# A change to a kernel

A Trainium2 kernel in raw Bass. Each change is traced through the code before it is run; then its result is given, and at the end why.

## The inputs

The reference program's inputs, by name, type and shape:

~~~text
x: float32 [8, 512, 2048]
ctx_4096: float32 [8, 512, 2048]
L0_ffn_W: float32 [2048, 2048]
L0_ffn_bias: float32 [2048]
L0_ffn_A: float32 [16, 16, 2048]
L0_ffn_Bf: float32 [16, 2048, 16]
L0_ffn_coeffs: float32 [16]
L0_ffn_scales: float32 [16]
~~~

## The kernel

This version passes the check below. Parts that the changes do not touch are left out, as marked.

~~~python
from contextlib import ExitStack
import numpy as np
import concourse.bass as bass
from concourse import mybir
F32 = mybir.dt.float32
F16 = mybir.dt.float16
I32 = mybir.dt.int32
ALU = mybir.AluOpType
ACT = mybir.ActivationFunctionType
AX = mybir.AxisListType
T = 128
BATCH, L, D = 8, 512, 2048
TB = L // T
WC = 512
CH = 256
CHUNKS = D // CH
N = BATCH * CHUNKS
SUB = CH // T
XB, VB, LB = 3, 2, 5
LAG, KQ, WR = 14, 4, 3
UNFOLD_FROM = 8
PW, PREPARED = 4, 8
TOPK = int(2 * np.log(L))
KEPT2 = TOPK - 8
NEG = -3.0e38
EPS = 1e-5
ROWS = BATCH * L
TILES = ROWS // T
OT = D // T
DB = D // T
EXPERTS, RANK = 16, 16
ER = EXPERTS * RANK // T
W_SCALE = 2.0 ** 14
H_SCALE = 2.0 ** 10
LAG_SCALE = 2.0 ** 12
EXP_BITS = 0x7F800000
INV_BITS = 0x7F000000
ROOT_BITS = 0x5F3759DF
LINKS, TILE_LINKS, ROOT_LINKS = 12, 9, 14
def position_order():
    p = np.arange(T)
    return np.concatenate([p, 2 * T - 1 - p, 2 * T + p, L - 1 - p])
def lag_order():
    n = np.arange(1, T)
    return np.concatenate([[T], n, [0], 2 * T - n])
def transform_matrices():
    half = 2 * T
    at, lag = np.arange(T) + 0.5, lag_order()
# ... lines 49 to 77 left out
def lags_of(weights):
    return weights.rearrange("p (h a l) -> p h a l", h=2, a=2)
def at_least(engine, sem, value):
    if isinstance(value, int) and value <= 0:
        return
    engine.wait_ge(sem, value)
def wait_apart(nc, engine, sem, value, cell):
    at_least(engine, sem, value)
    nc.vector.memset(cell, 0.0)
# ... lines 87 to 91 left out
        at = base + 4 * i
# ... lines 93 to 104 left out
def inverse_root_of_tile(nc, dve, veps, root, sq, out, gain, link, base):
    nc.vector.tensor_scalar(root.bitcast(I32), veps.bitcast(I32), -0.5, float(ROOT_BITS), ALU.mult, ALU.add
                            ).then_inc(link, 1)
    for i in range(3):
        last = i == 2
        factor = gain if last else 1.0
        at = base + 3 * i
        dve.wait_ge(link, at + 1)
        nc.vector.tensor_scalar(sq, root, root, veps, ALU.mult, ALU.mult).then_inc(link, 1)
        dve.wait_ge(link, at + 2)
        nc.vector.tensor_scalar(sq, sq, -0.5 * factor, 1.5 * factor, ALU.mult, ALU.add).then_inc(link, 1)
        dve.wait_ge(link, at + 3)
        op = nc.vector.tensor_scalar(out if last else root, sq, root, None, ALU.mult)
        if last:
            return op
        op.then_inc(link, 1)
class Shared:
    def __init__(self, nc, ctx, x, values, consts):
        sb = lambda name, shape, dt=F32: ctx.enter_context(nc.sbuf_tensor(name, shape, dt))
        sem = lambda name: ctx.enter_context(nc.semaphore(name))
# ... lines 125 to 139 left out
    def load_x(self, sp, n):
        sp.dma_start(self.xs[n % XB][:, :, :], chunk_of(self.x, n)).then_inc(self.x_in[n % XB], 16)
    def load_v(self, sp, n):
        sp.dma_start(self.vs[n % VB][:, :, :], chunk_of(self.values, n)).then_inc(self.v_in[n % VB], 16)
        sp.dma_start(self.last[n % LB][:, :], last_row_of(self.values, n).partition_broadcast(T)
                     ).then_inc(self.last_in[n % LB], 16)
    def load_fold(self, sp):
        sp.dma_start(self.fold[:], self.consts["fold"]).then_inc(self.const_in[0], 16)
    def load_matrices(self, sp):
        for name, dst in (("inv", self.inv), ("lags", self.lags), ("ident16", self.ident16), ("out", self.outm)):
            sp.dma_start(dst[:], self.consts[name]).then_inc(self.const_in[1], 16)
def columns_of(n):
    return slice((n % CHUNKS) * CH, (n % CHUNKS + 1) * CH)
def chunk_of(dram, n):
    return dram[n // CHUNKS, :, columns_of(n)].rearrange("(k p) d -> p k d", p=T)
def parts_of(dram, n):
    return dram[n // CHUNKS, :, :, columns_of(n)].rearrange("k p d -> p k d")
def last_row_of(dram, n):
    return dram[n // CHUNKS, 3 * T, columns_of(n)]
def flow(nc, shared, x, W, A, Bf, coeffs, scales, parts, x1s, hrow, bias, whi, wlo, wscale, out):
    x_rows = x.rearrange("b l d -> (b l) d")
    stat, fold, lag_mat, inv, outm = shared.stat, shared.fold, shared.lags, shared.inv, shared.outm
    xs, vs, last = shared.xs, shared.vs, shared.last
    part_rows = parts.rearrange("b k p d -> (b k p) d")
    windows = CHUNKS * (BATCH - 1) + LAG + CHUNKS
    with ExitStack() as ctx:
        sb = lambda name, shape, dt=F32: ctx.enter_context(nc.sbuf_tensor(name, shape, dt))
        sem = lambda name: ctx.enter_context(nc.semaphore(name))
# ... lines 168 to 175 left out
        with ExitStack() as early:
            pre = lambda name, shape, dt=F32: early.enter_context(nc.sbuf_tensor(name, shape, dt))
            a_sb = pre("p_a", [T, ER, D])
            bt_sb = pre("p_bt", [T, ER, D])
            w_sb = pre("p_w", [T, PW, D])
            p_hi = [pre(f"p_hi{i}", [T, D], F16) for i in range(2)]
            p_lo = [pre(f"p_lo{i}", [T, D], F16) for i in range(2)]
            p_hi_t = [pre(f"p_hi_t{i}", [T, DB, T], F16) for i in range(2)]
            p_lo_t = pre("p_lo_t", [T, DB, T], F16)
        b_in_sb = w_sb[:, 2:4, :].rearrange("p a d -> p (a d)").rearrange("p (e i r) -> p e i r", e=EXPERTS, i=OT)
        spare = sb("f_spare", [T, D])
        row_hi = sb("f_rowhi", [T, D], F16)
        row_lo = sb("f_rowlo", [T, D], F16)
        w_hi = [sb(f"f_whi{i}", [T, TB, KQ, T], F16) for i in range(WR)]
        w_lo = [sb(f"f_wlo{i}", [T, TB, KQ, T], F16) for i in range(WR)]
        h_hi = [sb(f"f_hhi{i}", [T, KQ, L], F16) for i in range(4)]
        h_lo = [sb(f"f_hlo{i}", [T, KQ, L], F16) for i in range(4)]
        y = sb("f_y", [T, TB, WC])
        x1p = sb("f_x1p", [T, TB, WC])
        scale_sb = sb("f_scale", [T, WC])
        bias_sb = sb("f_bias", [T, WC])
        f_bn = sb("f_bn", [T, 4, 6])
        f_mv = sb("f_mv", [T, 2])
        f_veps, f_root, f_sq, f_gain, f_shift = (
            sb(f"f_{name}", [T, 1]) for name in ("veps", "root", "sq", "gain", "shift"))
        rows = [sb(f"a_rows{i}", [T, D]) for i in range(2)]
        row_sums, minus_mean, squares = (sb(f"a_{name}", [T, 2 * TB]) for name in ("row_sums", "minus_mean", "squares"))
# ... lines 203 to 236 left out
        ps = ctx.enter_context(nc.psum_tensor("a_ps", [T, 4, 2, CH], F32))
        f_ps = ctx.enter_context(nc.psum_tensor("f_ps", [T, TB, WC], F32))
# ... lines 239 to 307 left out
        delta_mm = sem("p_delta_mm")
# ... lines 309 to 328 left out
        x1_out = sem("f_x1_out")
# ... lines 330 to 333 left out
        f_link = sem("f_link")
        f_gain_done = sem("f_gain_done")
        f_shift_done = sem("f_shift_done")
        h_done = sem("f_h_done")
        hi_done = sem("f_hi_done")
        lo_done = sem("f_lo_done")
        product_mm = sem("f_product_mm")
        y_done = sem("f_y_done")
        y_added = sem("f_y_added")
        x1p_in = sem("f_x1p_in")
        scale_in = sem("f_scale_in")
        bias_in = sem("f_bias_in")
        bias_added = sem("f_bias_added")
        out_out = sem("f_out_out")
        block = ctx.enter_context(nc.Block())
        def stats_tile(w):
            if 1 <= w <= 4:
                return w - 1
            if w >= 5 and (w - 5) % CHUNKS < 4 and (w - 5) // CHUNKS < BATCH - 2:
                return TB * ((w - 5) // CHUNKS + 1) + (w - 5) % CHUNKS
            return None
        def closed_batch(w):
            if w == 5:
                return 1
            return (w - 13) // CHUNKS + 2 if w >= 13 and (w - 13) % CHUNKS == 0 and (w - 13) // CHUNKS < BATCH - 2 else None
        def rows_job(w):
            return sum(stats_tile(i) is not None or row_tile(i) is not None for i in range(w % 2, w + 1, 2))
        def row_tile(w):
            if w >= 9 and (w - 9) % CHUNKS < 4 and (w - 9) // CHUNKS < BATCH:
                return TB * ((w - 9) // CHUNKS) + (w - 9) % CHUNKS
            return None
        def product_window(w):
            b, i = divmod(w - LAG, CHUNKS)
            return (b, i) if 0 <= b < BATCH else None
        def folded_once(n):
            return UNFOLD_FROM <= n < LAG
        def turned_by_dma(n):
            at = product_window(n)
            return n < N and at is not None
        def halved_odd(n):
            return turned_by_dma(n)
        def odd_joins(n):
            return SUB * sum(halved_odd(i) for i in range(n))
        def dma_turns(n):
            return sum(turned_by_dma(i) for i in range(n))
        def finished_group(w):
            at = product_window(w - 1)
            return 4 * at[0] + at[1] // 2 if at and at[1] % 2 else None
        @block.sync
        def _(sp):
            def load_x(n):
                if n < N:
                    at_least(sp, q_mm, 2 * (n - XB + 1))
                    shared.load_x(sp, n)
# ... lines 388 to 393 left out
            def load_rows(w):
# ... lines 395 to 400 left out
                source = r if m is None else m + TB
                sp.dma_start(rows[w % 2][:, :], x_rows[source * T:(source + 1) * T, :]).then_inc(rows_in[w % 2], 16)
            def store_parts(n):
                sp.wait_ge(out_moved, n + 1)
                sp.dma_start(parts_of(parts, n), so[:, :, :]).then_inc(parts_out, 16)
            def turn_weights(n):
                at_least(sp, w0_mm, 2 * n)
                for part, written in enumerate((scaled, w_low)):
                    sp.wait_ge(written, SUB * (n + 1))
                    sp.dma_start_transpose(w_lag[:, part, :, :], w_row[:, part, :, :].rearrange("p g l -> p (g l)")
                                           ).then_inc(w_dma, 16)
            def store_x1(w, r):
                sp.wait_ge(row_added[w % 2], 16 * (r // 2 + 1))
                sp.dma_start(x1s[r * T:(r + 1) * T, :], rows[w % 2][:, :]).then_inc(x1_out, 16)
            def store_h(r):
                sp.wait_ge(hi_done, r + 1)
                sp.dma_start(hrow[0, r * T:(r + 1) * T, :], row_hi[:, :]).then_inc(h_out, 16)
                sp.wait_ge(lo_done, r + 1)
                sp.dma_start(hrow[1, r * T:(r + 1) * T, :], row_lo[:, :]).then_inc(h_out, 16)
            def unit_read(u):
                g, q = u // 4, u % 4
# ... lines 422 to 427 left out
            def load_weights(u):
                if u >= 16 * BATCH:
                    return
                unit_read(u - WR)
                o, q = u % 16 // 4, u % 4
                for dst, source in ((w_hi, whi), (w_lo, wlo)):
                    sp.dma_start(dst[u % WR][:, :, :, :].rearrange("p a k o -> p (a k o)"),
                                 source[:, o, q].rearrange("p a k o -> p (a k o)")).then_inc(w_in[u % WR], 16)
            def load_h(b, q):
                if b >= BATCH:
                    return
                unit_read(16 * (b - 1) + 12 + q)
                sp.wait_ge(h_out, 32 * TB * (b + 1))
                cols = slice(q * KQ * T, (q + 1) * KQ * T)
                for dst, part in ((h_hi, 0), (h_lo, 1)):
                    sp.dma_start_transpose(dst[q][:, :, :], hrow[part, b * L:(b + 1) * L, cols]).then_inc(h_in[q], 16)
            def load_group(g):
                if g >= 4 * BATCH:
                    return
                b, cols = g // 4, slice(g % 4 * WC, (g % 4 + 1) * WC)
                at_least(sp, y_done, TB * g)
                sp.dma_start(scale_sb[:, :], wscale[cols].partition_broadcast(T)).then_inc(scale_in, 16)
                at_least(sp, bias_added, g)
                sp.dma_start(bias_sb[:, :], bias[cols].partition_broadcast(T)).then_inc(bias_in, 16)
                at_least(sp, out_out, 16 * g)
                sp.wait_ge(x1_out, 16 * TB * (b + 1))
                sp.dma_start(x1p[:, :, :], x1s[b * L:(b + 1) * L, cols].rearrange("(i p) d -> p i d", p=T)
                             ).then_inc(x1p_in, 16)
            def store_group(g):
                b, cols = g // 4, slice(g % 4 * WC, (g % 4 + 1) * WC)
                if g == 4 * BATCH - 1:
                    for t in range(TB):
                        sp.wait_ge(y_added, TB * g + t + 1)
                        sp.dma_start(out[b, t * T:(t + 1) * T, cols], x1p[:, t, :]).then_inc(out_out, 16)
                    return
                sp.wait_ge(y_added, TB * (g + 1))
                sp.dma_start(out[b, :, cols].rearrange("(i p) d -> p i d", p=T), x1p[:, :, :]).then_inc(out_out, 16)
            def load_tile(n):
                if n >= OT:
                    return
                if n < 2:
                    sp.wait_ge(x_bn_done, TB)
                elif n < PW:
                    sp.wait_ge(b_packed, 2 * ER)
                else:
                    sp.wait_ge(p_lo_done, n - PW + 1)
                sp.dma_start(w_sb[:, n % PW, :], W[n * T:(n + 1) * T, :]).then_inc(pw_in[n % PW], 16)
            def turn_high(n):
                sp.wait_ge(p_hi_done, n + 1)
                at_least(sp, p_hi_out, 16 * (n - 1))
                sp.dma_start_transpose(p_hi_t[n % 2][:, :, :], p_hi[n % 2][:, :]).then_inc(p_hi_turned, 16)
            def turn_low(n):
                sp.wait_ge(p_lo_done, n + 1)
                at_least(sp, p_lo_out, 16 * n)
                sp.dma_start_transpose(p_lo_t[:, :, :], p_lo[n % 2][:, :]).then_inc(p_lo_turned, 16)
            def tile_of(dram, n):
                return dram[:, n // TB, :, n % TB].rearrange("p q k o -> p q (k o)")
            def store_high(n):
                sp.wait_ge(p_hi_turned, 16 * (n + 1))
                sp.dma_start(tile_of(whi, n), p_hi_t[n % 2][:, :, :].rearrange("p (q k) o -> p q (k o)", k=KQ)
                             ).then_inc(p_hi_out, 16)
            def store_low(n):
                sp.wait_ge(p_lo_turned, 16 * (n + 1))
                sp.dma_start(tile_of(wlo, n), p_lo_t[:, :, :].rearrange("p (q k) o -> p q (k o)", k=KQ)
                             ).then_inc(p_lo_out, 16)
            def load_first_rows(k, dst):
                sp.dma_start(dst, x_rows[k * T:(k + 1) * T, :]).then_inc(px_in[k], 16)
# ... lines 495 to 501 left out
            shared.load_matrices(sp)
            sp.dma_start(ident, shared.consts["ident"]).then_inc(shared.ident_in, 16)
            shared.load_v(sp, 1)
            shared.load_x(sp, 1)
            sp.dma_start(b_in_sb, Bf.rearrange("e (p i) r -> p e (i r)", i=OT)).then_inc(b_in, 16)
            per = EXPERTS // ER
            for h in range(ER):
                for vec, dst in ((coeffs, mix), (scales, mix2)):
                    part = vec[h * per:(h + 1) * per].unsqueeze(1).broadcast_to([per, RANK])
                    sp.dma_start(dst[:, h:h + 1], part.unsqueeze(2)).then_inc(mix_in, 16)
            load_x(2)
            sp.dma_start(a_sb[:, :, :], A.rearrange("(h e) r d -> (e r) h d", h=ER)).then_inc(a_in, 16)
# ... lines 514 to 519 left out
            for w in range(windows + 1):
# ... lines 521 to 528 left out
                if at:
                    load_weights(unit + 2)
                if at and at[1] == 0 and at[0] > 0:
                    for q in range(2, 4):
                        load_h(at[0], q)
                if g is not None:
                    store_group(g)
                    load_group(g + 1)
                if row_tile(w - 1) is not None:
                    store_h(row_tile(w - 1))
                if w > PREPARED:
                    load_rows(w + 1)
                if at and at[1] == 7:
                    for q in range(2):
# ... lines 543 to 551 left out
                if w == LAG - 1:
                    sp.wait_ge(p_hi_out, 16 * OT)
                    sp.wait_ge(p_lo_out, 16 * OT)
                    sp.wait_ge(scale_out, 16 * OT)
                    load_weights(0)
                    load_weights(1)
                    load_group(0)
                if turned_by_dma(w):
                    turn_weights(w)
                if at:
                    load_weights(unit + 3)
                load_v(w + 3)
                if w == LAG - 1:
                    for q in range(4):
                        load_h(0, q)
                if made:
                    store_high(2 * w - 3)
                if 1 < w <= PREPARED:
                    turn_low(2 * w - 3)
                    load_tile(2 * w - 3 + PW)
                    store_low(2 * w - 3)
                if w == PREPARED + 2:
                    turn_low(OT - 1)
                    store_low(OT - 1)
                if PREPARED + 1 <= w < PREPARED + 1 + TB:
                    for n in range(TB * (w - PREPARED - 1), TB * (w - PREPARED)):
                        sp.dma_start(wscale[n * T:(n + 1) * T].unsqueeze(1), down[:, n:n + 1]).then_inc(scale_out, 16)
                if 1 <= w <= N:
                    store_parts(w - 1)
            sp.wait_ge(out_out, 16 * (4 * BATCH - 1 + TB))
        @block.tensor
        def _(pe):
            def fold_matmul(pair, j, k, source):
                return nc.tensor.matmul(ps[:, pair, j, :], fold[:, k, :], source, start=True, stop=True)
            def fold_two(pair, j, terms):
                for i, (k, source) in enumerate(terms):
                    mm = nc.tensor.matmul(ps[:, pair, j, :], fold[:, k, :], source, start=(i == 0), stop=(i == 1))
                return mm
# ... lines 590 to 639 left out
            def turn_weights(n):
                for part, written in enumerate((scaled, w_low)):
                    turned = ps[:, part, :, :].rearrange("p j c -> p (j c)").bitcast(F16)
                    pe.wait_ge(w_low, SUB * (n + 1))
                    pe.wait_ge(written, SUB * (n + 1))
                    for i in range(SUB * TB):
                        mm = nc.tensor.transpose(turned[:, i * T:(i + 1) * T],
                                                 w_row[:, part, i // TB, i % TB * T:(i % TB + 1) * T],
                                                 shared.ident16[:, :])
                    mm.then_inc(w_turned, 1)
# ... lines 650 to 689 left out
            def product(at, i):
                if at is None:
                    return
                b, part = at
                o, k = part // 2, 8 * (part % 2) + i
                q, kq = k // KQ, k % KQ
                u = 16 * b + 4 * o + q
                if kq == 0:
                    pe.wait_ge(w_in[u % WR], 32 * (u // WR + 1))
                    if o == 0:
                        pe.wait_ge(h_in[q], 32 * (b + 1))
                for t in range(TB):
                    if k == 0:
                        at_least(pe, y_done, 16 * b + 4 * o + t - 3)
                    rows_t = slice(t * T, (t + 1) * T)
                    nc.tensor.matmul(f_ps[:, t, :], h_hi[q][:, kq, rows_t], w_hi[u % WR][:, :, kq, :],
                                     start=(k == 0), stop=False)
                    nc.tensor.matmul(f_ps[:, t, :], h_hi[q][:, kq, rows_t], w_lo[u % WR][:, :, kq, :],
                                     start=False, stop=False)
                    mm = nc.tensor.matmul(f_ps[:, t, :], h_lo[q][:, kq, rows_t], w_hi[u % WR][:, :, kq, :],
                                          start=False, stop=(k == DB - 1))
                    if k == DB - 1:
                        mm.then_inc(product_mm, 1)
                if kq == KQ - 1 and k < DB - 1:
                    mm.then_inc(w_read, 1)
# ... lines 715 to 779 left out
            def copy(out, source, **how):
                return nc.scalar.activation(out, source, ACT.Copy, **how)
# ... lines 782 to 797 left out
            def raise_upper(n):
                act.wait_ge(w1_used, 2 * (n + 1))
                copy(tu[0:1, 0, :], last[n % LB][0:1, :], scale=L * LAG_SCALE).then_inc(u_raised, 1)
            def raise_lower(n):
                act.wait_ge(w0_used, 2 * (n + 1))
                copy(tf[0:1, 0, :], last[n % LB][0:1, :], scale=L * LAG_SCALE).then_inc(f_raised, 1)
# ... lines 804 to 825 left out
            def move_values(n):
                at_least(act, w0_used, 2 * (n - 1))
                move_spectrum(n, vk[n % 2], v_mm, v_moved, v_patched)
            def move_upper(n):
                move_spectrum(n, uk[n % 2], u_mm, u_moved, u_patched)
# ... lines 831 to 874 left out
            def row_high(w, r):
                act.wait_ge(h_done, r + 1)
                at_least(act, h_out, 32 * r)
                copy(row_hi[:, :], rows[w % 2][:, :]).then_inc(hi_done, 1)
# ... lines 879 to 885 left out
            def tile_scaled(n):
                q = n % PW
                act.wait_ge(pw_scale_known, n + 1)
                copy(w_sb[:, q, :], w_sb[:, q, :], scale=up[n % 2][:, 0:1]).then_inc(pw_scaled, 1)
# ... lines 890 to 947 left out
        def _(pool):
            def pairs(t):
                return t.rearrange("p (a j) c -> p j a c", j=2)
            def add(whole, part, op):
                return nc.gpsimd.tensor_tensor(whole, whole, part, op)
            def fold_values(n):
                if n >= N:
                    return
                v = vs[n % VB]
                pool.wait_ge(shared.v_in[n % VB], 16 * (n // VB + 1))
                at_least(pool, u_mm, 2 * n)
                by_half = pairs(v[:, :, :])
                nc.gpsimd.tensor_tensor(tv[:, 0:2, :], by_half[:, 0], by_half[:, 1], ALU.add).then_inc(v_paired, 1)
                pool.wait_ge(v_paired, n + 1)
                pool.wait_ge(doubled, n + 1)
                add(tv[:, 0:2, :], twice[:, :].unsqueeze(1).broadcast_to([T, 2, CH]), ALU.subtract
                    ).then_inc(v_lowered, 1)
                pool.wait_ge(v_lowered, n + 1)
                halved = nc.gpsimd.tensor_tensor(tv[:, 2:4, :], by_half[:, 0], by_half[:, 1], ALU.subtract)
                if folded_once(n):
                    halved.then_inc(v_folded, 1)
                    return
                halved.then_inc(v_halved, 1)
                pool.wait_ge(v_halved, n + 1 - sum(folded_once(i) for i in range(n)))
                by_half = pairs(tv[:, :, :])
                nc.gpsimd.tensor_tensor(v[:, 0:2, :], by_half[:, 0], by_half[:, 1], ALU.add)
                nc.gpsimd.tensor_tensor(v[:, 2:4, :], by_half[:, 0], by_half[:, 1], ALU.subtract
                                        ).then_inc(v_folded, 1)
            def fold_queries(n):
                if n >= N:
                    return
                q = xs[n % XB]
                pool.wait_ge(q_normed, n + 1)
                at_least(pool, q_folded, n)
                nc.gpsimd.tensor_tensor(tq[:, 0:2, :], q[:, 0:2, :], q[:, 2:4, :], ALU.add)
                nc.gpsimd.tensor_tensor(tq[:, 2:4, :], q[:, 0:2, :], q[:, 2:4, :], ALU.subtract
                                        ).then_inc(q_halved, 1)
                pool.wait_ge(q_halved, n + 1)
                by_half = pairs(tq[:, :, :])
                nc.gpsimd.tensor_tensor(q[:, 0:2, :], by_half[:, 0], by_half[:, 1], ALU.add)
                nc.gpsimd.tensor_tensor(q[:, 2:4, :], by_half[:, 0], by_half[:, 1], ALU.subtract
                                        ).then_inc(q_folded, 1)
            def add_products(n):
                pool.wait_ge(q_used, 2 * (n + 1))
                add(prod[:, 0:2, :], term[:, 0:2, :], ALU.add).then_inc(prod_added, 1)
                nc.gpsimd.tensor_tensor(prod[:, 2:4, :], term[:, 2:4, :], prod[:, 2:4, :], ALU.subtract
                                        ).then_inc(prod_added, 1)
            def add_upper(n):
                pool.wait_ge(w1_used, 2 * (n + 1))
                add(zu[:, 2:4, :], tu[:, 2:4, :], ALU.subtract)
                pool.wait_ge(u_raised, n + 1)
                add(zu[:, 0:2, :], tu[:, 0:2, :], ALU.add).then_inc(zu_added, 1)
            def add_lower(n):
                pool.wait_ge(w0_used, 2 * (n + 1))
                add(zv[:, 0:2, :], tw[:, 0:2, :], ALU.add)
                add(zv[:, 2:4, :], tw[:, 2:4, :], ALU.subtract).then_inc(z_paired, 1)
                add(zf[:, 2:4, :], tf[:, 2:4, :], ALU.subtract)
                pool.wait_ge(f_raised, n + 1)
                add(zf[:, 0:2, :], tf[:, 0:2, :], ALU.add)
                pool.wait_ge(z_paired, n + 1)
                pool.wait_ge(zu_added, n + 1)
                add(zu[:, 0:2, :], zv[:, 0:2, :], ALU.add)
                add(zu[:, 2:4, :], zv[:, 2:4, :], ALU.add).then_inc(z_added, 1)
            def add_row(w, r):
                pool.wait_ge(rows_in[w % 2], 16 * rows_job(w))
                pool.wait_ge(parts_out, 16 * CHUNKS * (r // TB + 1))
                nc.gpsimd.dma_start(rows[w % 2][:, :], part_rows[r * T:(r + 1) * T, :], accum_op=ALU.add
                                    ).then_inc(row_added[w % 2], 16)
            def row_low(w, r):
                pool.wait_ge(hi_done, r + 1)
                at_least(pool, h_out, 32 * r)
                nc.gpsimd.tensor_tensor(row_lo[:, :], rows[w % 2][:, :], row_hi[:, :], ALU.subtract).then_inc(lo_done, 1)
            def add_bias(g):
                pool.wait_ge(x1p_in, 16 * (g + 1))
                pool.wait_ge(bias_in, 16 * (g + 1))
                add(x1p[:, :, :], bias_sb[:, :].unsqueeze(1).broadcast_to([T, TB, WC]), ALU.add
                    ).then_inc(bias_added, 1)
            def add_group(g):
                pool.wait_ge(bias_added, g + 1)
                for t in range(TB):
                    pool.wait_ge(y_done, TB * g + t + 1)
                    add(x1p[:, t, :], y[:, t, :], ALU.add).then_inc(y_added, 1)
            nc.gpsimd.memset(rows_but_0[:, :], 1.0).then_inc(mask_set, 1)
            pool.wait_ge(mask_set, 1)
            nc.gpsimd.memset(rows_but_0[0:1, :], 0.0).then_inc(mask_set, 1)
            def tile_low(n):
                pool.wait_ge(p_hi_done, n + 1)
                at_least(pool, p_lo_turned, 16 * (n - 1))
                nc.gpsimd.tensor_tensor(p_lo[n % 2][:, :], w_sb[:, n % PW, :], p_hi[n % 2][:, :], ALU.subtract
                                        ).then_inc(p_lo_done, 1)
# ... lines 1038 to 1040 left out
            fold_values(1)
            fold_queries(1)
            for w in range(windows + 1):
                r, g, at = row_tile(w), finished_group(w), product_window(w)
                if 0 < w < N:
                    add_products(w)
                if row_tile(w - 1) is not None:
                    row_low(w - 1, row_tile(w - 1))
                if g is not None:
                    add_group(g)
                if 1 <= w <= N:
                    add_upper(w - 1)
                if r is not None:
                    add_row(w, r)
                if 1 <= w <= N:
                    add_lower(w - 1)
                if w == PREPARED + 2:
                    tile_low(OT - 1)
                if 1 < w <= PREPARED + 1:
                    tile_low(2 * w - 4)
                fold_queries(w + 2)
                fold_values(w + 2)
                if 1 < w <= PREPARED:
                    tile_low(2 * w - 3)
                if at and at[1] % 2 == 1:
                    add_bias(4 * at[0] + at[1] // 2)
        @block.vector
        def _(dve):
            def product(out, a, b):
                return nc.vector.tensor_tensor(out, a, b, ALU.mult)
            def twice_over(spectrum):
                return spectrum.rearrange("p j c -> p (j c)").unsqueeze(1).broadcast_to([T, 2, 2 * CH])
            def paired(blocks):
                return blocks.rearrange("p (a j) c -> p a (j c)", a=2)
            def four_over(spectrum):
                return spectrum.rearrange("p j c -> p (j c)").unsqueeze(1).unsqueeze(1).broadcast_to([T, 2, 2, 2 * CH])
            def both(blocks):
                return blocks.rearrange("p b (a j) c -> p b a (j c)", a=2)
            def multiply_queries(n):
# ... lines 1080 to 1084 left out
                dve.wait_ge(q_mm, 2 * n + 1)
                product(paired(prod[:, :, :]), twice_over(ps[:, 2, :, :]), paired(v[:, 0:4, :])).then_inc(q_used, 1)
                dve.wait_ge(q_mm, 2 * n + 2)
                product(paired(term), twice_over(ps[:, 3, :, :]), paired(v[:, 2:6, :])).then_inc(q_used, 1)
            def multiply_upper(n):
                u = uk[n % 2]
                at_least(dve, out_mm, 2 * n)
                dve.wait_ge(w1_mm, 2 * n + 1)
                dve.wait_ge(u_patched, n + 1)
                product(paired(zu[:, :, :]), twice_over(ps[:, 0, :, :]), paired(u[:, 0:4, :])).then_inc(w1_used, 1)
                dve.wait_ge(w1_mm, 2 * n + 2)
                product(paired(tu[:, :, :]), twice_over(ps[:, 1, :, :]), paired(u[:, 2:6, :])).then_inc(w1_used, 1)
            def multiply_lower(n):
                at_least(dve, z_added, n)
# ... lines 1099 to 1116 left out
            def largest(n):
                for g in range(SUB):
                    wait_apart(nc, dve, corr_folded, SUB * n + g + 1, idle[:, 7 * g:7 * g + 1])
                    nc.vector.max(top_a[:, g, :], corr[:, g, :]).then_inc(top_a_found, 1)
                for g in range(SUB):
                    dve.wait_ge(top_a_found, SUB * n + g + 1)
                    nc.vector.tensor_scalar(minus_max[:, g:g + 1], top_a[:, g, 0:1], -1.0, None, ALU.mult
                                            ).then_inc(max_negated, 1)
            def choose(n):
                for g in range(SUB):
                    wait_apart(nc, dve, exp_done, SUB * n + g + 1, idle[:, 1 + g:2 + g])
                    nc.vector.match_replace(corr[:, g, :], top_a[:, g, :], corr[:, g, :], NEG).then_inc(first_marked, 1)
                for g in range(SUB):
                    wait_apart(nc, dve, first_marked, SUB * n + g + 1, idle[:, 3 + g:4 + g])
                    nc.vector.max(top_b[:, g, :], corr[:, g, :]).then_inc(top_b_found, 1)
                dve.wait_ge(top_b_found, SUB * (n + 1))
                nc.vector.memset(top_b[:, :, KEPT2:8], NEG).then_inc(top_b_cut, 1)
                wait_apart(nc, dve, top_b_cut, n + 1, idle[:, 5:6])
                for g in range(SUB):
                    nc.vector.match_replace(corr[:, g, :], top_b[:, g, :], corr[:, g, :], NEG).then_inc(all_marked, 1)
                for g in range(SUB):
                    dve.wait_ge(all_marked, SUB * n + g + 1)
                    nc.vector.scalar_tensor_tensor(out=corr[:, g, :], in0=corr[:, g, :], scalar=NEG, in1=wts[:, g, :],
                                                   op0=ALU.is_le, op1=ALU.mult, accum_out=total[:, g:g + 1]
                                                   ).then_inc(kept, 1)
                for g in range(SUB):
                    dve.wait_ge(kept, SUB * n + g + 1)
                    nc.vector.tensor_scalar(total[:, g:g + 1], total[:, g:g + 1], 1.0 / LAG_SCALE, None, ALU.mult
                                            ).then_inc(total_scaled, 1)
                for g in range(SUB):
                    dve.wait_ge(total_scaled, SUB * n + g + 1)
                    nc.vector.reciprocal(share[:, g:g + 1], total[:, g:g + 1]).then_inc(share_known, 1)
                for g in range(SUB):
                    dve.wait_ge(far_copied, SUB * n + g + 1)
                    by_lag, copied = lags_of(corr[:, g, :]), side[:, g, :].rearrange("p (h l) -> p h l", h=2)
                    near, far = by_lag[:, :, 0, 1:T], by_lag[:, :, 1, 1:T]
                    nc.vector.tensor_tensor(far, near, copied[:, :, 1:T], ALU.subtract)
                    nc.vector.tensor_tensor(near, near, copied[:, :, 1:T], ALU.add).then_inc(lags_folded, 1)
            def weights_low(n):
                for g in range(SUB):
                    dve.wait_ge(scaled, SUB * n + g + 1)
                    dve.wait_ge(lags_folded, SUB * n + g + 1)
                    nc.vector.scalar_tensor_tensor(out=w_row[:, 1, g, :], in0=corr[:, g, :], scalar=share[:, g:g + 1],
                                                   in1=w_row[:, 0, g, :], op0=ALU.mult, op1=ALU.subtract
                                                   ).then_inc(w_low, 1)
            def close_statistics(w):
                of = closed_batch(w)
                if of is None:
                    return
                first = TB * (of - 1) % (2 * TB)
                gain, columns = stat[:, of % 2, :, :], slice(first, first + TB)
                dve.wait_ge(rows_done, TB * of)
                dve.wait_ge(q_normed, CHUNKS * (of - 1))
                link, base = root_link, ROOT_LINKS * (of - 1)
                nc.vector.scalar_tensor_tensor(out=s_veps[:, :], in0=squares[:, columns], scalar=1.0 / D, in1=eps4[:, :],
                                               op0=ALU.mult, op1=ALU.add).then_inc(link, 1)
                dve.wait_ge(link, base + 1)
                nc.vector.scalar_tensor_tensor(out=s_root[:, :].bitcast(I32), in0=s_veps[:, :].bitcast(I32), scalar=-0.5,
                                               in1=bits4[:, :], op0=ALU.mult, op1=ALU.add).then_inc(link, 1)
                for i in range(3):
                    at = base + 4 * i
                    dve.wait_ge(link, at + 2)
                    nc.vector.tensor_tensor(s_sq[:, :], s_root[:, :], s_veps[:, :], ALU.mult).then_inc(link, 1)
                    dve.wait_ge(link, at + 3)
                    nc.vector.tensor_tensor(s_sq[:, :], s_sq[:, :], s_root[:, :], ALU.mult).then_inc(link, 1)
                    dve.wait_ge(link, at + 4)
                    nc.vector.scalar_tensor_tensor(out=s_sq[:, :], in0=s_sq[:, :], scalar=-0.5, in1=three_halves[:, :],
                                                   op0=ALU.mult, op1=ALU.add).then_inc(link, 1)
                    dve.wait_ge(link, at + 5)
                    nc.vector.tensor_tensor(gain[:, 0, :] if i == 2 else s_root[:, :], s_root[:, :], s_sq[:, :], ALU.mult
                                            ).then_inc(link, 1)
                dve.wait_ge(link, base + ROOT_LINKS)
                nc.vector.tensor_tensor(gain[:, 1, :], minus_mean[:, columns], gain[:, 0, :], ALU.mult
                                        ).then_inc(stat_done, 1)
# ... lines 1191 to 1202 left out
                wait_apart(nc, dve, bn_done, r + 1, idle[:, 6:7])
                nc.vector.bn_aggr(f_mv[:, :], f_bn[:, :, :].rearrange("p a s -> p (a s)")).then_inc(mv_done, 1)
                dve.wait_ge(mv_done, r + 1)
                nc.vector.tensor_scalar(f_veps[:, :], f_mv[:, 1:2], EPS, None, ALU.add).then_inc(f_var_done, 1)
            def row_gain(r):
                dve.wait_ge(f_var_done, r + 1)
                inverse_root_of_tile(nc, dve, f_veps[:, :], f_root[:, :], f_sq[:, :], f_gain[:, :], H_SCALE, f_link,
                                     TILE_LINKS * r).then_inc(f_gain_done, 1)
                dve.wait_ge(f_gain_done, r + 1)
                nc.vector.tensor_scalar(f_shift[:, :], f_mv[:, 0:1], f_gain[:, 0:1], -1.0, ALU.mult, ALU.mult
                                        ).then_inc(f_shift_done, 1)
            def scale_group(g):
                dve.wait_ge(scale_in, 16 * (g + 1))
                for t in range(TB):
                    dve.wait_ge(product_mm, TB * g + t + 1)
                    at_least(dve, y_added, TB * (g - 1) + t + 1)
                    product(y[:, t, :], f_ps[:, t, :], scale_sb[:, :]).then_inc(y_done, 1)
            def first_statistics(k, source):
                dve.wait_ge(px_in[k], 16)
                for j in range(4):
                    op = nc.vector.bn_stats(x_bn[k][:, j, :], source[:, j * WC:(j + 1) * WC])
                op.then_inc(x_bn_done, 1)
            def first_gain():
# ... lines 1226 to 1238 left out
            def weigh(h):
                dve.wait_ge(b_turned, h + 1)
                by_row = bt_sb[:, h, :].rearrange("e (p i) -> e i p", i=OT)
                nc.vector.tensor_scalar(by_row, f_ps[:, :, :].rearrange("p a (i o) -> p (a i) o", o=T), mix[:, h:h + 1],
                                        None, ALU.mult).then_inc(b_weighted, 1)
            def tile_add(n, j):
                if j == 0:
                    dve.wait_ge(pw_in[n % PW], 16 * (n // PW + 1))
                dve.wait_ge(delta_mm, TB * n + j + 1)
                part = w_sb[:, n % PW, j * WC:(j + 1) * WC]
                nc.vector.tensor_tensor(part, part, f_ps[:, j, :], ALU.add).then_inc(pw_added, 1)
            def tile_scale(n):
                total_w = sums_w[n % 2]
# ... lines 1252 to 1271 left out
            for w in range(windows + 1):
# ... lines 1273 to 1294 left out
                    weigh(0)
                if w < N:
                    part_corr(w)
                    largest(w)
                    choose(w)
                    weights_low(w)
                close_statistics(w)
                if w == 0:
                    weigh(1)
                if 0 < w <= PREPARED:
                    tile_scale(2 * w - 2)
                    for j in range(TB - 1):
                        tile_add(2 * w - 1, j)
                if r is not None:
                    row_statistics(w, r)
                if 1 <= w <= N:
                    part_output(w - 1)
                if r is not None:
                    row_gain(r)
                if 0 < w <= PREPARED:
                    tile_add(2 * w - 1, TB - 1)
def program(nc, x, values, W, bias, A, Bf, coeffs, scales, consts, out):
    parts = nc.dram_tensor("parts_scratch", [BATCH, 4, T, D], F32, kind="Internal").ap()
    x1s = nc.dram_tensor("x1_scratch", [ROWS, D], F32, kind="Internal").ap()
    hrow = nc.dram_tensor("h_scratch", [2, ROWS, D], F16, kind="Internal").ap()
    whi = nc.dram_tensor("whi_scratch", [T, D // WC, DB // KQ, TB, KQ, T], F16, kind="Internal").ap()
    wlo = nc.dram_tensor("wlo_scratch", [T, D // WC, DB // KQ, TB, KQ, T], F16, kind="Internal").ap()
    wscale = nc.dram_tensor("wscale_scratch", [D], F32, kind="Internal").ap()
    with ExitStack() as ctx:
        shared = Shared(nc, ctx, x, values, consts)
        flow(nc, shared, x, W, A, Bf, coeffs, scales, parts, x1s, hrow, bias, whi, wlo, wscale, out)
_INS = ["x", "ctx_4096", "L0_ffn_W", "L0_ffn_bias", "L0_ffn_A", "L0_ffn_Bf", "L0_ffn_coeffs", "L0_ffn_scales"]
def kernel(**inputs):
    import concourse.bacc as _bacc
    from concourse.bass_utils import run_bass_kernel_spmd as _run
    nc = _bacc.Bacc("TRN2", target_bir_lowering=False, num_devices=1, dynamic_dma_scratch_size=2048)
    arrays, args, consts = {}, [], {}
    for name in _INS:
        a = np.asarray(inputs[name])
        if name in ("x", "ctx_4096"):
            a = a[:, position_order()]
        a = np.ascontiguousarray(a)
        arrays[f"in_{name}_dram"] = a
        args.append(nc.dram_tensor(f"in_{name}_dram", a.shape, mybir.dt.from_np(a.dtype), kind="ExternalInput").ap())
    for name, a in transform_matrices().items():
        a = np.ascontiguousarray(a if a.dtype == np.float16 else a.astype(np.float32))
        arrays[f"const_{name}_dram"] = a
        consts[name] = nc.dram_tensor(f"const_{name}_dram", a.shape, mybir.dt.from_np(a.dtype), kind="ExternalInput").ap()
    out = nc.dram_tensor("out_0_dram", (BATCH, L, D), F32, kind="ExternalOutput").ap()
    program(nc, *args, consts, out)
    r = _run(nc, [arrays], core_ids=[0])
    return r.results[0]["out_0_dram"][:, np.argsort(position_order())]
~~~

## The check

Each version is built for the chip and then run in the instruction-level simulator with its race detector on. The run must end, and the outputs must be finite and agree with the reference within bounds. A version can fail by a data race, a semaphore race, a deadlock, NaN or inf, wrong values, a read of memory that it has not written, or a refusal by the build. The simulator fills memory that was never written with NaN and refuses most reads of bytes that still belong to an earlier tile.

## Change 1, to the kernel above

~~~diff
--- before.py
+++ after.py
@@ -156,8 +156,9 @@
     return dram[n // CHUNKS, :, :, columns_of(n)].rearrange("k p d -> p k d")
 def last_row_of(dram, n):
     return dram[n // CHUNKS, 3 * T, columns_of(n)]
-def flow(nc, shared, x, W, A, Bf, coeffs, scales, parts, x1s, hrow, bias, whi, wlo, wscale, out):
+def flow(nc, shared, x, W, A, Bf, coeffs, scales, parts, hrow, bias, whi, wlo, wscale, out):
     x_rows = x.rearrange("b l d -> (b l) d")
+    out_rows = out.rearrange("b l d -> (b l) d")
     stat, fold, lag_mat, inv, outm = shared.stat, shared.fold, shared.lags, shared.inv, shared.outm
     xs, vs, last = shared.xs, shared.vs, shared.last
     part_rows = parts.rearrange("b k p d -> (b k p) d")
@@ -183,17 +184,15 @@
             p_hi_t = [pre(f"p_hi_t{i}", [T, DB, T], F16) for i in range(2)]
             p_lo_t = pre("p_lo_t", [T, DB, T], F16)
         b_in_sb = w_sb[:, 2:4, :].rearrange("p a d -> p (a d)").rearrange("p (e i r) -> p e i r", e=EXPERTS, i=OT)
-        spare = sb("f_spare", [T, D])
+        bias_rows = sb("f_bias", [T, D])
         row_hi = sb("f_rowhi", [T, D], F16)
         row_lo = sb("f_rowlo", [T, D], F16)
         w_hi = [sb(f"f_whi{i}", [T, TB, KQ, T], F16) for i in range(WR)]
         w_lo = [sb(f"f_wlo{i}", [T, TB, KQ, T], F16) for i in range(WR)]
         h_hi = [sb(f"f_hhi{i}", [T, KQ, L], F16) for i in range(4)]
         h_lo = [sb(f"f_hlo{i}", [T, KQ, L], F16) for i in range(4)]
-        y = sb("f_y", [T, TB, WC])
-        x1p = sb("f_x1p", [T, TB, WC])
-        scale_sb = sb("f_scale", [T, WC])
-        bias_sb = sb("f_bias", [T, WC])
+        y = [sb(f"f_y{i}", [T, TB, WC]) for i in range(2)]
+        scale_sb = [sb(f"f_scale{i}", [T, WC]) for i in range(2)]
         f_bn = sb("f_bn", [T, 4, 6])
         f_mv = sb("f_mv", [T, 2])
         f_veps, f_root, f_sq, f_gain, f_shift = (
@@ -339,12 +338,10 @@
         lo_done = sem("f_lo_done")
         product_mm = sem("f_product_mm")
         y_done = sem("f_y_done")
-        y_added = sem("f_y_added")
-        x1p_in = sem("f_x1p_in")
-        scale_in = sem("f_scale_in")
+        scale_in = [sem(f"f_scale_in{i}") for i in range(2)]
         bias_in = sem("f_bias_in")
-        bias_added = sem("f_bias_added")
-        out_out = sem("f_out_out")
+        bias_out = [sem(f"f_bias_out{i}") for i in range(2)]
+        out_out = [sem(f"f_out_out{i}") for i in range(2)]
         block = ctx.enter_context(nc.Block())
         def stats_tile(w):
             if 1 <= w <= 4:
@@ -411,7 +408,7 @@
                                            ).then_inc(w_dma, 16)
             def store_x1(w, r):
                 sp.wait_ge(row_added[w % 2], 16 * (r // 2 + 1))
-                sp.dma_start(x1s[r * T:(r + 1) * T, :], rows[w % 2][:, :]).then_inc(x1_out, 16)
+                sp.dma_start(out_rows[r * T:(r + 1) * T, :], rows[w % 2][:, :]).then_inc(x1_out, 16)
             def store_h(r):
                 sp.wait_ge(hi_done, r + 1)
                 sp.dma_start(hrow[0, r * T:(r + 1) * T, :], row_hi[:, :]).then_inc(h_out, 16)
@@ -441,27 +438,15 @@
                 cols = slice(q * KQ * T, (q + 1) * KQ * T)
                 for dst, part in ((h_hi, 0), (h_lo, 1)):
                     sp.dma_start_transpose(dst[q][:, :, :], hrow[part, b * L:(b + 1) * L, cols]).then_inc(h_in[q], 16)
-            def load_group(g):
+            def load_bias():
+                sp.wait_ge(delta_mm, TB * OT)
+                sp.dma_start(bias_rows[:, :], bias.partition_broadcast(T)).then_inc(bias_in, 16)
+            def load_scale(g):
                 if g >= 4 * BATCH:
                     return
-                b, cols = g // 4, slice(g % 4 * WC, (g % 4 + 1) * WC)
-                at_least(sp, y_done, TB * g)
-                sp.dma_start(scale_sb[:, :], wscale[cols].partition_broadcast(T)).then_inc(scale_in, 16)
-                at_least(sp, bias_added, g)
-                sp.dma_start(bias_sb[:, :], bias[cols].partition_broadcast(T)).then_inc(bias_in, 16)
-                at_least(sp, out_out, 16 * g)
-                sp.wait_ge(x1_out, 16 * TB * (b + 1))
-                sp.dma_start(x1p[:, :, :], x1s[b * L:(b + 1) * L, cols].rearrange("(i p) d -> p i d", p=T)
-                             ).then_inc(x1p_in, 16)
-            def store_group(g):
-                b, cols = g // 4, slice(g % 4 * WC, (g % 4 + 1) * WC)
-                if g == 4 * BATCH - 1:
-                    for t in range(TB):
-                        sp.wait_ge(y_added, TB * g + t + 1)
-                        sp.dma_start(out[b, t * T:(t + 1) * T, cols], x1p[:, t, :]).then_inc(out_out, 16)
-                    return
-                sp.wait_ge(y_added, TB * (g + 1))
-                sp.dma_start(out[b, :, cols].rearrange("(i p) d -> p i d", p=T), x1p[:, :, :]).then_inc(out_out, 16)
+                cols = slice(g % 4 * WC, (g % 4 + 1) * WC)
+                at_least(sp, y_done, TB * (g - 1))
+                sp.dma_start(scale_sb[g % 2][:, :], wscale[cols].partition_broadcast(T)).then_inc(scale_in[g % 2], 16)
             def load_tile(n):
                 if n >= OT:
                     return
@@ -532,8 +517,7 @@
                     for q in range(2, 4):
                         load_h(at[0], q)
                 if g is not None:
-                    store_group(g)
-                    load_group(g + 1)
+                    load_scale(g + 2)
                 if row_tile(w - 1) is not None:
                     store_h(row_tile(w - 1))
                 if w > PREPARED:
@@ -555,7 +539,8 @@
                     sp.wait_ge(scale_out, 16 * OT)
                     load_weights(0)
                     load_weights(1)
-                    load_group(0)
+                    load_scale(0)
+                    load_scale(1)
                 if turned_by_dma(w):
                     turn_weights(w)
                 if at:
@@ -564,6 +549,8 @@
                 if w == LAG - 1:
                     for q in range(4):
                         load_h(0, q)
+                if w == PREPARED:
+                    load_bias()
                 if made:
                     store_high(2 * w - 3)
                 if 1 < w <= PREPARED:
@@ -578,7 +565,11 @@
                         sp.dma_start(wscale[n * T:(n + 1) * T].unsqueeze(1), down[:, n:n + 1]).then_inc(scale_out, 16)
                 if 1 <= w <= N:
                     store_parts(w - 1)
-            sp.wait_ge(out_out, 16 * (4 * BATCH - 1 + TB))
+            sp.wait_ge(x1_out, 16 * TILES)
+            for i in range(2):
+                sp.wait_ge(bias_out[i], 16 * TILES // 2)
+            sp.wait_ge(out_out[0], 16 * 2 * BATCH)
+            sp.wait_ge(out_out[1], 16 * (2 * BATCH - 1 + TB))
         @block.tensor
         def _(pe):
             def fold_matmul(pair, j, k, source):
@@ -1017,16 +1008,24 @@
                 pool.wait_ge(hi_done, r + 1)
                 at_least(pool, h_out, 32 * r)
                 nc.gpsimd.tensor_tensor(row_lo[:, :], rows[w % 2][:, :], row_hi[:, :], ALU.subtract).then_inc(lo_done, 1)
-            def add_bias(g):
-                pool.wait_ge(x1p_in, 16 * (g + 1))
-                pool.wait_ge(bias_in, 16 * (g + 1))
-                add(x1p[:, :, :], bias_sb[:, :].unsqueeze(1).broadcast_to([T, TB, WC]), ALU.add
-                    ).then_inc(bias_added, 1)
+            def add_bias(r):
+                pool.wait_ge(bias_in, 16)
+                pool.wait_ge(x1_out, 16 * (r + 1))
+                nc.gpsimd.dma_start(out_rows[r * T:(r + 1) * T, :], bias_rows[:, :], accum_op=ALU.add
+                                    ).then_inc(bias_out[r % 2], 16)
             def add_group(g):
-                pool.wait_ge(bias_added, g + 1)
-                for t in range(TB):
-                    pool.wait_ge(y_done, TB * g + t + 1)
-                    add(x1p[:, t, :], y[:, t, :], ALU.add).then_inc(y_added, 1)
+                b, cols = g // 4, slice(g % 4 * WC, (g % 4 + 1) * WC)
+                for i in range(2):
+                    pool.wait_ge(bias_out[i], 16 * TB // 2 * (b + 1))
+                if g == 4 * BATCH - 1:
+                    for t in range(TB):
+                        pool.wait_ge(y_done, TB * g + t + 1)
+                        nc.gpsimd.dma_start(out[b, t * T:(t + 1) * T, cols], y[g % 2][:, t, :], accum_op=ALU.add
+                                            ).then_inc(out_out[g % 2], 16)
+                    return
+                pool.wait_ge(y_done, TB * (g + 1))
+                nc.gpsimd.dma_start(out[b, :, cols].rearrange("(i p) d -> p i d", p=T), y[g % 2][:, :, :],
+                                    accum_op=ALU.add).then_inc(out_out[g % 2], 16)
             nc.gpsimd.memset(rows_but_0[:, :], 1.0).then_inc(mask_set, 1)
             pool.wait_ge(mask_set, 1)
             nc.gpsimd.memset(rows_but_0[0:1, :], 0.0).then_inc(mask_set, 1)
@@ -1044,14 +1043,18 @@
                 r, g, at = row_tile(w), finished_group(w), product_window(w)
                 if 0 < w < N:
                     add_products(w)
+                if r is not None and r % TB > 0:
+                    add_row(w, r)
                 if row_tile(w - 1) is not None:
                     row_low(w - 1, row_tile(w - 1))
+                if 1 <= w <= N:
+                    add_upper(w - 1)
+                if r is not None and r % TB == 0:
+                    add_row(w, r)
+                if row_tile(w - 1) is not None:
+                    add_bias(row_tile(w - 1))
                 if g is not None:
                     add_group(g)
-                if 1 <= w <= N:
-                    add_upper(w - 1)
-                if r is not None:
-                    add_row(w, r)
                 if 1 <= w <= N:
                     add_lower(w - 1)
                 if w == PREPARED + 2:
@@ -1062,8 +1065,6 @@
                 fold_values(w + 2)
                 if 1 < w <= PREPARED:
                     tile_low(2 * w - 3)
-                if at and at[1] % 2 == 1:
-                    add_bias(4 * at[0] + at[1] // 2)
         @block.vector
         def _(dve):
             def product(out, a, b):
@@ -1206,17 +1207,18 @@
                 nc.vector.tensor_scalar(f_veps[:, :], f_mv[:, 1:2], EPS, None, ALU.add).then_inc(f_var_done, 1)
             def row_gain(r):
                 dve.wait_ge(f_var_done, r + 1)
+                at_least(dve, h_done, r)
                 inverse_root_of_tile(nc, dve, f_veps[:, :], f_root[:, :], f_sq[:, :], f_gain[:, :], H_SCALE, f_link,
                                      TILE_LINKS * r).then_inc(f_gain_done, 1)
                 dve.wait_ge(f_gain_done, r + 1)
                 nc.vector.tensor_scalar(f_shift[:, :], f_mv[:, 0:1], f_gain[:, 0:1], -1.0, ALU.mult, ALU.mult
                                         ).then_inc(f_shift_done, 1)
             def scale_group(g):
-                dve.wait_ge(scale_in, 16 * (g + 1))
+                dve.wait_ge(scale_in[g % 2], 16 * (g // 2 + 1))
+                at_least(dve, out_out[g % 2], 16 * (g // 2))
                 for t in range(TB):
                     dve.wait_ge(product_mm, TB * g + t + 1)
-                    at_least(dve, y_added, TB * (g - 1) + t + 1)
-                    product(y[:, t, :], f_ps[:, t, :], scale_sb[:, :]).then_inc(y_done, 1)
+                    product(y[g % 2][:, t, :], f_ps[:, t, :], scale_sb[g % 2][:, :]).then_inc(y_done, 1)
             def first_statistics(k, source):
                 dve.wait_ge(px_in[k], 16)
                 for j in range(4):
@@ -1298,7 +1300,6 @@
                     largest(w)
                     choose(w)
                     weights_low(w)
-                close_statistics(w)
                 if w == 0:
                     weigh(1)
                 if 0 < w <= PREPARED:
@@ -1313,16 +1314,16 @@
                     row_gain(r)
                 if 0 < w <= PREPARED:
                     tile_add(2 * w - 1, TB - 1)
+                close_statistics(w)
 def program(nc, x, values, W, bias, A, Bf, coeffs, scales, consts, out):
     parts = nc.dram_tensor("parts_scratch", [BATCH, 4, T, D], F32, kind="Internal").ap()
-    x1s = nc.dram_tensor("x1_scratch", [ROWS, D], F32, kind="Internal").ap()
     hrow = nc.dram_tensor("h_scratch", [2, ROWS, D], F16, kind="Internal").ap()
     whi = nc.dram_tensor("whi_scratch", [T, D // WC, DB // KQ, TB, KQ, T], F16, kind="Internal").ap()
     wlo = nc.dram_tensor("wlo_scratch", [T, D // WC, DB // KQ, TB, KQ, T], F16, kind="Internal").ap()
     wscale = nc.dram_tensor("wscale_scratch", [D], F32, kind="Internal").ap()
     with ExitStack() as ctx:
         shared = Shared(nc, ctx, x, values, consts)
-        flow(nc, shared, x, W, A, Bf, coeffs, scales, parts, x1s, hrow, bias, whi, wlo, wscale, out)
+        flow(nc, shared, x, W, A, Bf, coeffs, scales, parts, hrow, bias, whi, wlo, wscale, out)
 _INS = ["x", "ctx_4096", "L0_ffn_W", "L0_ffn_bias", "L0_ffn_A", "L0_ffn_Bf", "L0_ffn_coeffs", "L0_ffn_scales"]
 def kernel(**inputs):
     import concourse.bacc as _bacc
~~~

### Trace

1. The hunks in order.
- `flow` loses `x1s` and gains `out_rows`, a row view of `out`.
- `spare` [T, D] becomes `bias_rows` [T, D]; `x1p` and `bias_sb` go; `y` and `scale_sb` become pairs.
- Semaphores: `y_added`, `x1p_in`, `bias_added` go; `scale_in`, `out_out` become pairs; `bias_out` is a new pair.
- `store_x1` writes `out_rows`.
- `load_group` and `store_group` give way to `load_bias` (waits `delta_mm` >= 64) and `load_scale`.
- Sync loop: `load_scale(g + 2)`, `load_scale(0)` and `(1)` at w = 13, `load_bias()` at w = 8, new final waits.
- Pool: `add_bias(r)` and `add_group(g)` become accumulating DMAs into `out`; the window order changes.
- Vector: `row_gain` gains an `h_done` wait; `scale_group` waits on `scale_in[g % 2]` and `out_out[g % 2]`; `close_statistics` moves to the end of the window.
- `program` drops `x1_scratch`.

2. Space and legality. SBUF per partition before: 8192 + 8192 + 8192 + 2048 + 2048 = 28672 bytes; after: 8192 + 16384 + 4096 = 28672. Semaphores: 3 removed, 4 added, net +1. `accum_op` DMAs are issued from GpSimd, which the Trainium skill (DMA: Bandwidth & Descriptors) names as the queue for accumulation. All operands are F32, none in PSUM. Each destination element is named once per DMA.

3. `bias_rows` and aliasing. The `early` tensors are released before `f_bias` is allocated, so `bias_rows` likely sits on the first 8 KiB of `a_sb` (16 KiB). Does the load overwrite `a_sb` while it is in use? `sp.wait_ge(delta_mm, TB * OT)` = 64 is the last delta matmul (`tile_add` waits `TB * n + j + 1`, maximum 4·15 + 4 = 64). The readers of `a_sb` are in `delta`, left out; the printed wait covers all 64 increments. `y[1]` takes the place of `x1p`, and `scale_sb[1]` that of `bias_sb`. `scale_sb[1]` is first written at w = 13 behind the `p_hi_out`, `p_lo_out`, `scale_out` waits, the point where `bias_sb` was first written; those waits stand for all 16 tiles finished. `y[1]` is first written in `scale_group(1)`, downstream of those loads. No printed line still names `spare`.

4. Can the wait at w = 8 block? `delta_mm` = 64 needs tile 15's deltas. These feed `tile_add(2 * w - 1, ...)` at w = 8 on the vector engine, whose `pw_in` comes from `load_tile(2w - 3 + PW)`: 2·7 − 3 + 4 = 15, issued at w = 7. What sync issues after `load_bias` in window 8 is `store_high(13)`, `turn_low(13)`, `load_tile(17)` (returns), `store_low(13)`, `store_parts(7)`. None produces an input of a delta matmul in the printed lines; f_ps is freed by `tile_add`, which needs only `pw_in` and `delta_mm`. No cycle appears, with `delta` unseen.

5. `add_bias(r)` against `store_x1`. Row tiles: r = 0..3 at w = 9..12, r = 4..7 at w = 17..20, up to r = 31 at w = 68. `add_bias(r)` runs at window w + 1 and waits `x1_out >= 16 * (r + 1)`. One semaphore serves all stores. Can store r + 1 fill the count while store r is in flight? In the new order, for r + 1 not a multiple of 4, `add_row(w + 1, r + 1)` comes before `add_bias(r)` in the same window, so `store_x1(r + 1)` could be released by `row_added`. What else orders them: `row_low(w, r)` precedes `add_bias(r)` and waits `hi_done >= r + 1`; `row_high` waits `h_done`, and the normalise step writes `rows[w % 2]` in place (`row_high` copies from `rows`). That overwrite must follow the completion of `store_x1(r)`, which reads the same buffer, so store r has landed before pool reaches the wait. The early `add_row(r + 1)` could put store r + 1 beside store r on `x1_out` as seen by the normaliser. The call site of `store_x1` (lines 543 to 551) and `row_normalise` are left out. Printed sync order: `store_h(r)` in window w + 1 waits `hi_done >= r + 1` and stands before lines 543 to 551, so a store issued there follows the landing of store r. Closed on that order, subject to the unseen call site.

6. `bias_out`. Tiles alternate by parity. `add_group(g)` waits `16 * TB // 2 * (b + 1)`: (64 // 2)·(b + 1) = 32(b + 1) on both. For b = 0, tiles 0 and 2 give 32 on slot 0. Groups finish at w = 16 + 8b, 18 + 8b, 20 + 8b, 22 + 8b. Bias of batch b + 1 is issued at w = 18 + 8b onward: at w = 18, `add_bias(4)` precedes `add_group(1)`. The wait for 32 was already met at w = 16 by `add_group(0)`, when only 32 had been issued. A wait for 32 while the count passes from 32 to 48 is satisfied by increments the pool already observed. For b = 1, the first wait for 64 is at w = 24; bias 4..7 issued at w = 18..21, bias 8 at w = 26. Exact. Final: 16·32 // 2 = 256 = 16 tiles each.

7. DRAM conflicts in `out`. Order per element: `store_x1` → `x1_out` → bias accumulate → `bias_out` → y accumulate. Groups of one batch use disjoint `cols`; concurrent bias DMAs touch batch b + 1 rows. The sum x1 + bias + y matches the old result. `bias_rows` is read after `bias_in >= 16`.

8. `y` ring. `scale_group(g)` waits `out_out[g % 2] >= 16 * (g // 2)`: g = 0, 1 none; g = 2 waits 16 on slot 0 from `add_group(0)`; g = 31 waits 240 on slot 1, groups 1..29. The next increment on that slot needs `y_done` from `scale_group(g)` itself, so the count is unambiguous. Finals: slot 0, 16 groups = 256; slot 1, 15 + 4 DMAs = 16·19 = 304, matching `16 * (2 * BATCH - 1 + TB)`.

9. `scale_sb` ring. `load_scale(g + 2)` waits `y_done >= 4(g + 1)`, all reads of group g, same slot. At w = 16, load 2 waits 4. `scale_group(2)` waits `scale_in[0] >= 32`; load 4 needs `y_done` 12, after it. g = 30, 31 return early. Sound.

10. Removed waits. `y_added` protected `y`; replaced in step 8. `add_group` now follows `add_upper`, `add_row`, `add_bias` on pool. `scale_group(g)` formerly needed `add_group(g - 1)`, now only g − 2, which is weaker. `add_row` for r % 4 = 0 needs `parts_out` 16·8(b + 1), from `store_parts(w - 2)`, and keeps its place after `add_upper`. For other r it moves ahead of `row_low(r - 1)`: it needs `rows_in` from `load_rows(w)` issued in window w − 1, and uses the other `rows` buffer. `add_bias(r)` needs only step 5's store.

11. `row_gain` and `close_statistics`. `h_done >= r` protects `f_gain` and `f_shift` from being overwritten before tile r − 1 is normalised; it depends on `f_shift_done` of r − 1, earlier on the same queue. `close_statistics` keeps its waits `rows_done` and `q_normed` and runs later in the same window; its consumer is left out.

12. Weighing. No certain fault was found. The riskiest new access is the bias accumulate behind the shared `x1_out`, closed by `row_low`'s `hi_done` wait and `pool.wait_ge(x1_out, 16 * (r + 1))`. Remaining risk: a semaphore race there or a cycle through unseen lines. The forecast is a pass.

Verdict before the run: it passes the check (chance of passing: 66 in 100).

### Result

The version passed the check.

## Why change 1 passed

A near version failed with a data race:

~~~text
RaceCondition: Single-core race (core 0)
WRITE(f_gain) without proper synchronization with prior op READ(f_gain) which is Activation instruction #1986, but this WRITE is only synchronized with Activation instructions through #1985.
Prior Instruction I-18019 : ACT Activation wait:S[f_x1_out]>=464 out=[dt.float32@a_rows1_set:[[2048, 128], [1, 2048]]] in=[dt.float32@a_rows1_set:[[2048, 128], [1, 2048]], dt.float32@f_shift_set:[[1, 128], [1, 1]], dt.float32@f_gain_set:[[1, 128], [1, 1]], 0] func=ActivationFunctionType.Identity  update:S[f_h_done]++1
[cut]
~~~

From that version to this one:

~~~diff
--- before.py
+++ after.py
@@ -1208,4 +1208,5 @@
             def row_gain(r):
                 dve.wait_ge(f_var_done, r + 1)
+                at_least(dve, h_done, r)
                 inverse_root_of_tile(nc, dve, f_veps[:, :], f_root[:, :], f_sq[:, :], f_gain[:, :], H_SCALE, f_link,
                                      TILE_LINKS * r).then_inc(f_gain_done, 1)
~~~

The change was most exposed at `f_gain`, a single [T, 1] buffer reused by every row tile. The last instruction of `inverse_root_of_tile` writes it on VectorE. The message shows the reader: a ScalarE `Identity` activation that rewrites `a_rows1` in place, takes `f_gain` and `f_shift` as operands and increments `f_h_done`. The near version failed because `WRITE(f_gain)` was ordered only through Activation #1985, while the read is #1986.

The added `at_least(dve, h_done, r)` makes `row_gain(r)` wait for the normalisation of tile r − 1. The reader's `f_x1_out>=464` is 16·29, likely tile 28. The rule comes from the message and agrees with the Trainium skill (Trainium Architecture — The Big Picture): engines run independently, and only a semaphore orders them.

The original kernel has the same write without this wait. What protected it was likely the old pool order: `row_low(r - 1)` waits `hi_done >= r`, which follows `row_high`'s `h_done >= r`, and it stood before `add_row(w, r)`, whose sum `row_statistics` likely awaits (wait not printed). Moving `add_row` ahead for `r % TB > 0` cut that chain. Tile 29 has `r % TB` = 1, which fits.

The new accumulations into `out` and the reuse of `y` stand behind printed waits: `x1_out`, then `bias_out`, then `out_out`. Behaviour on a chip is not run.

The trace in hindsight. Step 11 decided it: it named `h_done >= r` as the guard of `f_gain` and `f_shift`. It did not tie that need to the reorder, which step 10 cleared on `rows_in` and the other `rows` buffer alone, and step 12 ranked `x1_out` as the riskiest place instead.

Step 10 is false in "`add_bias(r)` needs only step 5's store": it also waits `bias_in >= 16`, as step 7 notes.

Steps 3, 4, 5 and 11 rested on left-out lines; the message confirms step 5's in-place write behind `x1_out`. The pass settles aliasing, cycle and semaphore doubts in the simulator only.

To carry over. When an instruction is moved ahead of another on one engine's queue, list the waits it used to stand behind and follow what they ordered downstream. A single-slot per-partition scalar written by VectorE and read by ScalarE then needs its own wait on the previous reader's semaphore, unless another wait still covers that read.
